# Two attention layers, a selected-expert feed-forward and a channel mix

A Trainium2 kernel in raw Bass, and a series of changes to it. Each change is traced through the code, then its result is given.

The kernel takes 32 blocks of 256 tokens by 128 channels, held in `x_sb`, through attention, an expert feed-forward and a channel mix. Each attention layer gives every engine its own queue of steps, and on every engine but sync a step walks positions 0 to NPOS - 1 while handling different stages of several blocks. Queries and keys are split into three bfloat16 parts in `parts`, with the remainder in one `resid` buffer, stored to a DRAM scratch and loaded back as stacked rows for the score matmuls. Attention buffers mostly rotate two or four deep by block number. Counted semaphores such as `qk_ready`, `part_rounded`, `part_taken`, `parts_ready` and `parts_stored` order one engine's reads and writes against another's.

## The inputs

The reference program's inputs, by name, type and shape:

~~~text
L0_attn_x: float32 [32, 256, 128]
L0_attn_w_in: float32 [384, 128]
L0_attn_b_in: float32 [384]
L0_attn_w_out: float32 [128, 128]
L0_attn_b_out: float32 [128]
L0_ffn_W_base: float32 [128, 128]
L0_ffn_b_base: float32 [128]
L0_ffn_Wd1: float32 [8, 128, 32]
L0_ffn_bd1: float32 [8, 32]
L0_ffn_Wd2: float32 [8, 32, 128]
L0_ffn_bd2: float32 [8, 128]
L0_ffn_Wa_down: float32 [8, 128, 64]
L0_ffn_ba_down: float32 [8, 64]
L0_ffn_Wa_up: float32 [8, 64, 128]
L0_ffn_ba_up: float32 [8, 128]
L1_attn_W_attn: float32 [128, 384]
L1_attn_W_proj: float32 [128, 128]
L1_ffn_W_r: float32 [128, 128]
L1_ffn_W_k: float32 [128, 128]
L1_ffn_W_v: float32 [128, 128]
L1_ffn_mu_r: float32 [128]
L1_ffn_mu_k: float32 [128]
~~~

## The kernel

This version passes the check below. Parts that the changes do not touch are left out, as marked.

~~~python
import concourse.bass as bass
from concourse import mybir
from contextlib import ExitStack
F32, BF16, U32 = mybir.dt.float32, mybir.dt.bfloat16, mybir.dt.uint32
ALU, ACT, AX = mybir.AluOpType, mybir.ActivationFunctionType, mybir.AxisListType
NB, T, D = 32, 256, 128
P = 128
NT = T // P
H, HD = 16, 8
NPART = 3
KROWS = NPART * NPART * HD
MROWS = NPART
NBUF = 3
EPS = 1e-5
class Seq:
    def __init__(self, const, turn=None, per_turn=0):
        self.const, self.turn, self.per_turn = const, turn, per_turn
    def __add__(self, k):
        return Seq(self.const + k, self.turn, self.per_turn)
    def __sub__(self, k):
        return self + -k
    def times(self, n, more=0):
        value = self.const * n + more
        return value if self.turn is None else self.turn * (self.per_turn * n) + value
def live(b):
    return b.turn is not None or 0 <= b.const < NB
def begun(b):
    return b.turn is not None or b.const >= 0
def upto(b, per=1, more=None):
    if b.turn is None and b.const >= NB:
        b, more = Seq(NB - 1), None
    return b.times(per, per if more is None else more)
# ... lines 33 to 35 left out
def run_steps(eng, step, first, last, behind=2, ahead=3, nbuf=NBUF):
    n = (NB - ahead - behind) // nbuf * nbuf
    for s in range(first, behind):
        step(Seq(s), s % nbuf)
    with eng.Fori(0, n // nbuf) as i:
        for k in range(nbuf):
            step(Seq(behind + k, i, nbuf), (behind + k) % nbuf)
    for s in range(behind + n, last + 1):
        step(Seq(s), s % nbuf)
def attention(nc, name, x_sb, x_loaded, w, causal):
    NBUF = 4
# ... lines 47 to 60 left out
    NA, NBC, NG = len(a_chunks), len(b_chunks), len(group_last)
    NP = 6 if causal else 8
    assert NBC % NP == 0 and NA % 2 == 0 and NBC % 2 == 0
    group_of = [next(g for g in range(NG) if group_last[g] >= c) for c in range(NBC)]
    LATE, PV_LATE = 4, 3
    NPOS = NBC + LATE
    at = [group_last[g] + LATE + PV_LATE for g in range(NG)]
    pv_now = [[g for g in range(NG) if at[g] == p] for p in range(NPOS)]
    pv_before = [[g for g in range(NG) if at[g] == NPOS + p] for p in range(NPOS)]
    TRANSPOSE_X, OUT_1, DEN, INVERT, SPREAD, RECIP_T, NORMALISE = 1, 3, 4, 5, 7, 9, 10
    if causal:
        PROJECT_Q, PROJECT_K, ROPE, PROJECT_V, VALUE = 2, 3, (3, 4), 6, 7
        MOVE_QK, ROUND1, REST1, ROUND2, REST2 = 4, 8, 9, 10, 11
        STATS, RSTD, SPLIT_MAX, OUT_PROJECT, UPDATE, CENTRE = 8, 10, 13, 13, 14, 13
    else:
        PROJECT_Q, PROJECT_K, ROPE, PROJECT_V, VALUE = 3, 3, (4, 4), 5, 6
        MOVE_QK, ROUND1, REST1, ROUND2, REST2 = 4, 5, 6, 8, 9
        STATS, RSTD, SPLIT_MAX, OUT_PROJECT, UPDATE, CENTRE = 13, 15, 16, 17, 18, 17
    OUT_0 = at[NG // 2 - 1] + 1
    scratch = nc.dram_tensor(f"{name}_scratch", (NBUF, 3 * NPART - 1, P, T), BF16).ap()
    ctx = ExitStack()
    with ctx:
        def sb(nm, shape, dt=F32):
            return ctx.enter_context(nc.sbuf_tensor(f"{name}_{nm}", shape, dt))
        def sem(nm):
            return ctx.enter_context(nc.semaphore(f"{name}_{nm}"))
# ... lines 87 to 108 left out
        def bank(nm):
            return ctx.enter_context(nc.psum_tensor(f"{name}_{nm}", [P, 512], F32))
# ... lines 111 to 141 left out
        NSTACK = 2
        apart = sem("apart")
        block = ctx.enter_context(nc.Block())
        @block.sync
        def _(sp):
            def step(s, r):
                b, n = s + 3, (r + 3) % NBUF
                if live(b):
                    sp.wait_ge(parts_ready, upto(b))
                    sp.sem_inc(apart, 1)
                    if begun(b - NBUF):
                        sp.wait_ge(b_scored, upto(b - NBUF, NBC))
                        sp.sem_inc(apart, 1)
                    for slot, first, count in ((0, 0, 2 * NPART), (2 * NPART, NPART, NPART - 1)):
                        sp.dma_start(scratch[n, slot:slot + count, :, :].rearrange("a p t -> p a t"),
                                     parts[:, n % 2, first:first + count, :]).then_inc(parts_stored, 16)
                    sp.wait_ge(parts_stored, b.times(32, 32))
                    sp.sem_inc(apart, 1)
                    if begun(b - 1):
                        sp.wait_ge(stacks_loaded, upto(b - 1, 16 * NSTACK))
                        sp.sem_inc(apart, 1)
                    sp.dma_start(qstack[0:KROWS, n, :], stack_rows(n, 0)).then_inc(stacks_loaded, 16)
                    sp.dma_start(kstack[0:KROWS, n, :], stack_rows(n, 1)).then_inc(stacks_loaded, 16)
                b, n = s + 1, (r + 1) % NBUF
                if live(b):
                    sp.wait_ge(maxT_ready, upto(b))
                    sp.sem_inc(apart, 1)
                    dst = qstack[KROWS:KROWS + MROWS, n, :].rearrange("p (h t) -> p h t", h=H)
                    sp.dma_start(dst, maxT[:, n, :]).then_inc(maxrow_loaded, 16)
            sp.wait_ge(consts_set, 4)
            run_steps(sp, step, -3, NB - 2, ahead=4, nbuf=NBUF)
        @block.gpsimd
        def _(pool):
            nc.gpsimd.memset(kstack[64:P, :, :], 1.0).then_inc(consts_set, 1)
            pool.wait_ge(consts_set, 1)
            nc.gpsimd.memset(vpad[:, :, :, :], 0.0).then_inc(consts_set, 1)
            pool.wait_ge(consts_set, 2)
            pairs = vpad[:, :, :, :].rearrange("p n t (g u) -> p (n t) g u", u=64)
            nc.gpsimd.memset(pairs[:, :, :, 8:16], 1.0).then_inc(consts_set, 1)
            nc.gpsimd.memset(pairs[:, :, :, 56:64], 1.0).then_inc(consts_set, 1)
            def mask(b, c):
                region, ab, kt, groups, q0 = b_chunks[c]
                pool.wait_ge(exp_done, upto(b, NBC, c + 1))
                pool.sem_inc(apart, 1)
                n = len(groups)
                tile = probs[:, c % NP, :].rearrange("p (g q) -> p g q", g=n)[:, :, 0:P]
                nc.gpsimd.affine_select(out=tile, in_=tile, compare_op=ALU.is_ge, fill=0.0, base=0,
                                        pattern=[[0, n], [1, P]], channel_multiplier=-1)\
                    .then_inc(probs_ready, 1)
            def rope_sum(s, r, i):
                b, n = s + 3, (r + 3) % NBUF
                if live(b):
                    pool.wait_ge(qk_moved, upto(b, 2, i + 1))
                    nc.gpsimd.tensor_tensor(qk[:, n % 2, i, :], roped[:, i, 0, :], roped[:, i, 1, :], ALU.add)\
                        .then_inc(qk_ready, 1)
            def rest1(s, r):
                b, n = s + 3, (r + 3) % NBUF
                if live(b):
                    pool.wait_ge(part_rounded, upto(b, 2, 1))
                    nc.gpsimd.tensor_tensor(resid[:, :, :], qk[:, n % 2, :, :], parts[:, n % 2, 0::NPART, :],
                                            ALU.subtract).then_inc(part_taken, 1)
            def rest2(s, r):
                b, n = s + 3, (r + 3) % NBUF
                if live(b):
                    pool.wait_ge(part_rounded, upto(b, 2))
                    nc.gpsimd.tensor_tensor(parts[:, n % 2, 2::NPART, :], resid[:, :, :],
                                            parts[:, n % 2, 1::NPART, :], ALU.subtract).then_inc(parts_ready, 1)
            def inverse_spread(s, r):
                b, n = s + 4, r
                if live(b):
                    pool.wait_ge(meanvar_done, upto(b, NT))
                    pool.sem_inc(apart, 1)
                    nc.gpsimd.tensor_scalar(vareps[:, n, :], meanvar[:, n, :, 1], EPS, None, ALU.add).then_inc(vareps_done, 1)
                    pool.wait_ge(vareps_done, b.times(1, 1))
                    pool.sem_inc(apart, 1)
                    nc.gpsimd.tensor_tensor(rstd[:, n, :], vareps[:, n, :], w["neghalf"][:, 0:NT], ALU.pow)\
                        .then_inc(rstd_done, 1)
            def split_max(s, r):
                b, n = s + 1, (r + 1) % NBUF
                if not live(b):
                    return
                pool.wait_ge(a_maxed, upto(b, NA))
                pool.sem_inc(apart, 1)
                m = [mparts[:, n, :, i, :] for i in range(NPART)]
                src = negmax[:, n, :, :]
                nc.gpsimd.tensor_copy(m[0], src).then_inc(msplit_step, 1)
                pool.wait_ge(msplit_step, b.times(3, 1))
                pool.sem_inc(apart, 1)
                nc.gpsimd.tensor_tensor(mresid[:, :, :], src, m[0], ALU.subtract).then_inc(msplit_step, 1)
                pool.wait_ge(msplit_step, b.times(3, 2))
                pool.sem_inc(apart, 1)
                nc.gpsimd.tensor_copy(m[1], mresid[:, :, :]).then_inc(msplit_step, 1)
                pool.wait_ge(msplit_step, b.times(3, 3))
                pool.sem_inc(apart, 1)
                nc.gpsimd.tensor_tensor(m[2], mresid[:, :, :], m[1], ALU.subtract).then_inc(mparts_ready, 1)
            def step(s, r):
                for p in range(NPOS):
                    if causal and p >= LATE and live(s):
                        mask(s, p - LATE)
                    for i in range(2):
                        if causal and p == ROPE[i] + 1:
                            rope_sum(s, r, i)
                    if p == REST1:
                        rest1(s, r)
                    if p == REST2:
                        rest2(s, r)
                    if p == RSTD:
                        inverse_spread(s, r)
                    if p == SPLIT_MAX:
                        split_max(s, r)
            run_steps(pool, step, -4, NB, ahead=4, nbuf=NBUF)
        @block.scalar
        def _(act):
            def move_out(b, n, region):
                if live(b):
                    act.wait_ge(pv_done, upto(b, NG, (region + 1) * NG // 2))
                    nc.scalar.activation(outT[:, n % 2, region * T:(region + 1) * T], bank_o[region][:, 0:T],
                                         ACT.Copy).then_inc(out_moved, 1)
            def exponential(s, r, c):
                if live(s):
# ... lines 262 to 264 left out
                    else:
                        if begun(s - 1):
                            act.wait_ge(pv_done, upto(s - 1, NG, group_of[c - NP + NBC] + 1))
                    nc.scalar.activation(probs[:, c % NP, :], bank_b[c % 2][:, :], ACT.Exp)\
                        .then_inc(exp_done, 1)
            def step(s, r):
                b, n = s + 3, (r + 3) % NBUF
                for p in range(NPOS):
                    if p == TRANSPOSE_X and live(b):
                        act.wait_ge(xnT_in_m0, upto(b))
                        nc.scalar.activation(xnT[:, n % 2, :], m0[:, 0:T], ACT.Copy).then_inc(xnT_ready, 1)
                    if p == OUT_1:
                        move_out(s - 1, (r - 1) % NBUF, 1)
                    if p >= LATE:
                        exponential(s, r, p - LATE)
                    if p == MOVE_QK and live(b) and not causal:
                        act.wait_ge(q_in_m1, upto(b))
                        nc.scalar.activation(qk[:, n % 2, 0, :], m1[:, 0:T], ACT.Identity,
                                             bias=w["bq_scaled"][:, :], scale=float(HD) ** -0.5).then_inc(qk_ready, 1)
                        nc.scalar.activation(qk[:, n % 2, 1, :], m1[:, T:2 * T], ACT.Identity, bias=w["bk"][:, :])\
                            .then_inc(qk_ready, 1)
                    if p == VALUE and live(b) and causal:
                        act.wait_ge(v_in_psum, upto(b))
                        for t in range(NT):
                            dst = strided_pairs(vpad[:, n, t, :].rearrange("p (g u) -> p g u", u=64))
                            src = m0[:, t * P:(t + 1) * P].rearrange("p (g a d) -> p g a d", a=2, d=HD)
                            nc.scalar.activation(dst, src, ACT.Copy).then_inc(v_ready, 1)
                    if p == ROUND1 and live(b):
                        act.wait_ge(qk_ready, upto(b, 2))
                        if begun(b - 2):
                            act.wait_ge(parts_stored, upto(b - 2, 32))
                        nc.scalar.activation(parts[:, n % 2, 0::NPART, :], qk[:, n % 2, :, :], ACT.Copy)\
                            .then_inc(part_rounded, 1)
                    if p == ROUND2 and live(b):
                        act.wait_ge(part_taken, upto(b))
                        nc.scalar.activation(parts[:, n % 2, 1::NPART, :], resid[:, :, :], ACT.Copy)\
                            .then_inc(part_rounded, 1)
                    if p == SPREAD and live(s - 1):
                        act.wait_ge(recip_done, upto(s - 1))
                        if begun(s - 2):
                            act.wait_ge(recip_in_o1, upto(s - 2))
                        ap = recip[:, (r - 1) % 2, :]
                        each16 = bass.AP(ap.tensor, ap.offset, [*[list(x) for x in ap.ap], [0, 16]])
                        nc.scalar.activation(recip16[:, :, :].rearrange("p a (h c) -> p (a h) c", c=16), each16,
                                             ACT.Copy).then_inc(recip_spread, 1)
                    if p == OUT_0:
                        move_out(s, r, 0)
                b, n = s + 1, (r + 1) % NBUF
                if live(b):
                    act.wait_ge(maxT_in_m0, upto(b))
                    nc.scalar.activation(maxT[:, n, :], maxT_ps, ACT.Copy).then_inc(maxT_ready, 1)
            run_steps(act, step, -3, NB, ahead=4, nbuf=NBUF)
        @block.vector
        def _(dve):
            def maxima(b, n, c):
                if live(b):
                    qt, heads, keys = a_chunks[c]
                    dve.wait_ge(a_scored, upto(b, NA, c + 1))
                    nc.vector.tensor_reduce(
                        out=negmax[:, n, qt, heads[0]:heads[-1] + 1],
                        in_=bank_a[c % 2][:, :].rearrange("p (h k) -> p h k", k=keys),
                        axis=AX.X, op=ALU.max, negate=True).then_inc(a_maxed, 1)
            def spread(s, r):
                b, n = s + 4, r
                if live(b):
# ... lines 330 to 334 left out
                    for t in range(NT):
                        nc.vector.bn_aggr(meanvar[:, n, t, :], stats[:, n, t, :]).then_inc(meanvar_done, 1)
            def centre(s, r):
                b, n = s + 4, r
                if live(b):
# ... lines 340 to 342 left out
                    for t in range(NT):
                        nc.vector.tensor_scalar(xn[:, n % 2, t, :], x_sb[:, bass.ds(b.times(T, t * P), P)],
                                                meanvar[:, n, t, 0:1], rstd[:, n, t:t + 1],
                                                ALU.subtract, ALU.mult).then_inc(xn_done, 1)
            def rope(s, r, i):
                b = s + 3
                if live(b) and causal:
                    dve.wait_ge((q_in_m1, k_in_m0)[i], upto(b))
                    if begun(b - 1):
                        dve.wait_ge(qk_ready, upto(b - 1, 2))
                    nc.vector.tensor_tensor(roped[:, i, :, :], (m1, m0)[i][:, :].rearrange("p (a t) -> p a t", a=2),
                                            w["rope"][:, i, :, :], ALU.mult).then_inc(qk_moved, 1)
            def value(s, r):
                b, n = s + 3, (r + 3) % NBUF
                if live(b) and not causal:
                    dve.wait_ge(v_in_psum, upto(b))
                    for t in range(NT):
                        dst = strided_pairs(vpad[:, n, t, :].rearrange("p (g u) -> p g u", u=64))
                        src = m0[:, t * P:(t + 1) * P].rearrange("p (g a d) -> p g a d", a=2, d=HD)
                        bias = w["bv"][:, :].rearrange("p (g a d) -> p g a d", a=2, d=HD)
                        nc.vector.tensor_tensor(dst, src, bias, ALU.add).then_inc(v_ready, 1)
            def invert(s, r):
                b, n = s - 1, (r - 1) % NBUF
# ... lines 366 to 373 left out
            def update(s, r):
                b = s - 1
                if live(b):
                    dve.wait_ge(y_in_psum, upto(b))
                    tile = x_sb[:, bass.ds(b.times(T), T)]
                    nc.vector.tensor_tensor(tile, m1[:, 0:T], tile, ALU.add).then_inc(x_updated, 1)
            def step(s, r):
                for p in range(NPOS):
                    for i in range(2):
                        if causal and p == ROPE[i]:
                            rope(s, r, i)
                    if p == INVERT:
                        invert(s, r)
                    if p < NA:
                        maxima(s + 1, (r + 1) % NBUF, p)
                    if p == VALUE:
                        value(s, r)
                    if p == NORMALISE:
                        normalise(s, r)
                    if p == UPDATE:
                        update(s, r)
                    if p == STATS:
                        spread(s, r)
                    if p == CENTRE:
                        centre(s, r)
            dve.wait_ge(consts_set, 4)
            if x_loaded is not None:
                dve.wait_ge(x_loaded, 32)
            run_steps(dve, step, -4, NB, ahead=4, nbuf=NBUF)
        @block.tensor
        def _(pe):
# ... lines 405 to 469 left out
            def transpose_x(s, r):
                b, n = s + 3, (r + 3) % NBUF
                if live(b):
# ... lines 473 to 475 left out
                    if begun(s):
                        pe.wait_ge(maxT_ready, upto(s))
                    for t in range(NT):
                        last = nc.tensor.transpose(m0[:, t * P:(t + 1) * P], xn[:, n % 2, t, :], w["ident"][:, :])
                    last.then_inc(xnT_in_m0, 1)
            def project_q(s, r):
                b, n = s + 3, (r + 3) % NBUF
                if live(b):
# ... lines 484 to 487 left out
                    nc.tensor.matmul(m1[:, T:2 * T], w["wqrot" if causal else "wk"][:, :], xnT[:, n % 2, :],
                                     start=True, stop=True).then_inc(q_in_m1, 1)
            def project_k(s, r):
                b, n = s + 3, (r + 3) % NBUF
                if live(b) and causal:
                    nc.tensor.matmul(m0[:, 0:T], w["wk"][:, :], xnT[:, n % 2, :], start=True, stop=True)
                    nc.tensor.matmul(m0[:, T:2 * T], w["wkrot"][:, :], xnT[:, n % 2, :],
                                     start=True, stop=True).then_inc(k_in_m0, 1)
            def project_v(s, r):
                b, n = s + 3, (r + 3) % NBUF
                if live(b):
                    if causal:
                        pe.wait_ge(qk_moved, upto(b, 2))
                    for t in range(NT):
                        last = nc.tensor.matmul(m0[:, t * P:(t + 1) * P], xnT[:, n % 2, t * P:(t + 1) * P],
                                                w["wv"][:, :], start=True, stop=True)
                    last.then_inc(v_in_psum, 1)
            def pick_den(s, r):
                b, n = s - 1, (r - 1) % NBUF
# ... lines 507 to 524 left out
            def project_out(s, r):
                b, n = s - 1, (r - 1) % NBUF
                if live(b):
                    pe.wait_ge(normed, upto(b))
                    pe.wait_ge(qk_moved if causal else qk_ready, upto(s + 3, 2))
                    for t in range(NT):
                        for region in range(2):
# ... lines 532 to 536 left out
            def transpose_max(s, r):
                b, n = s + 1, (r + 1) % NBUF
                if live(b):
# ... lines 540 to 542 left out
                    for t in range(NT):
                        last = nc.tensor.transpose(
                            maxT_ps[:, t * P:(t + 1) * P],
                            mparts[:, n, t, :, :].rearrange("p a h -> p (a h)"), w["ident_bf"][:, :])
                    last.then_inc(maxT_in_m0, 1)
            def step(s, r):
                for p in range(NPOS):
                    if p == TRANSPOSE_X:
                        transpose_x(s, r)
                    if p == PROJECT_Q:
                        project_q(s, r)
                    if p == PROJECT_K:
                        project_k(s, r)
                    if p == PROJECT_V:
                        project_v(s, r)
                    if p == DEN:
                        pick_den(s, r)
                    if p == RECIP_T:
                        spread_recip(s, r)
                    if p == OUT_PROJECT:
                        project_out(s, r)
                    if p < NA:
                        score_a(s + 1, (r + 1) % NBUF, p)
                    if p >= LATE:
                        score_b(s, r, p - LATE)
                    for g in pv_before[p]:
                        weigh(s - 1, (r - 1) % NBUF, g)
                    for g in pv_now[p]:
                        weigh(s, r, g)
                transpose_max(s, r)
            pe.wait_ge(consts_set, 4)
            run_steps(pe, step, -3, NB, ahead=4, nbuf=NBUF)
def expert_ffn(nc, x_sb, w, wa_down, ba_down, wa_up, ba_up):
    NBF = 5
    E, HE, R = 8, 32, 64
    XC, OC, H1C, HXW = P, 2 * P, 2 * P + 1, 3 * P + 1
    MC = 2 * P + 1
    ctx = ExitStack()
    with ctx:
        def sb(nm, shape, dt=F32):
            return ctx.enter_context(nc.sbuf_tensor(f"f0_{nm}", shape, dt))
        def sem(nm):
            return ctx.enter_context(nc.semaphore(f"f0_{nm}"))
# ... lines 586 to 602 left out
        def bank(nm):
            return ctx.enter_context(nc.psum_tensor(f"f0_{nm}", [P, 512], F32))
# ... lines 605 to 617 left out
        NCONST = 2
# ... lines 619 to 622 left out
        def _(sp):
            for n in range(NBF):
                sp.dma_start(wu_sel[R + 1:R + 2, n, :], w["b_base_dram"]).then_inc(base_loaded, 16)
            sp.wait_ge(base_loaded, 16 * NBF)
            def step(s, n):
                if not live(s):
                    return
                sp.wait_ge(expert_known, upto(s))
                sp.sem_inc(apart, 1)
                if begun(s - NBF):
                    sp.wait_ge(y_in_psum, upto(s - NBF))
                    sp.sem_inc(apart, 1)
                e = sp.value_load(best_at[0:1, n, 0:1], min_val=0, max_val=E - 1)
                sp.dma_start(wd_sel[:, n, :], wa_down[bass.ds(e * D, D), :]).then_inc(adapter_loaded[n], 16)
                sp.dma_start(bd_sel[:, n, :], ba_down[bass.ds(e * R, R), :]).then_inc(adapter_loaded[n], 16)
                sp.dma_start(wu_sel[0:R, n, :], wa_up[bass.ds(e * R, R), :]).then_inc(adapter_loaded[n], 16)
                sp.dma_start(wu_sel[R:R + 1, n, :], ba_up[bass.ds(e, 1), :]).then_inc(adapter_loaded[n], 16)
            steps(sp, step, 0, NB - 1)
        @block.gpsimd
        def _(pool):
            nc.gpsimd.memset(hx[:, :, :, OC:OC + 1], 1.0).then_inc(consts_set, 1)
            pool.wait_ge(consts_set, 1)
            nc.gpsimd.memset(hidT[R:R + 2, :, :], 1.0).then_inc(consts_set, 1)
            def step(s, n):
                b, n = s + 2, (n + 2) % NBF
                if live(b):
                    pool.wait_ge(meanvar_done, upto(b, NT))
                    pool.sem_inc(apart, 1)
                    nc.gpsimd.tensor_scalar(vareps[:, n, :], meanvar[:, n, :, 1], EPS, None, ALU.add)\
                        .then_inc(vareps_done, 1)
                    pool.wait_ge(vareps_done, upto(b))
                    nc.gpsimd.tensor_tensor(rstd[:, n, :], vareps[:, n, :], w["neghalf"][:, 0:NT], ALU.pow)\
                        .then_inc(rstd_done, 1)
            steps(pool, step, -2, NB - 3)
        @block.scalar
        def _(act):
            def step(s, r):
                b, n = s + 1, (r + 1) % NBF
                if live(b):
                    act.wait_ge(xnT_in_psum, upto(b))
                    nc.scalar.activation(xnT[:, n, :], ps_x[:, 0:T], ACT.Copy, accum_out=xsum[:, n:n + 1])\
                        .then_inc(xnT_ready, 1)
                b, n = s - 2, (r - 2) % NBF
                if live(b):
                    act.wait_ge(down_in_psum, upto(b))
                    nc.scalar.activation(hidT[0:R, n, :], ps_d[0:R, 0:T], ACT.Relu, bias=bd_sel[:, n, :])\
                        .then_inc(hid_ready, 1)
                b, n = s + 1, (r + 1) % NBF
                if live(b):
                    act.wait_ge(h_biased, upto(b))
                    if begun(b - NBF):
                        act.wait_ge(moments_in_psum, upto(b - NBF, 2))
                    for t in range(NT):
                        ap = hx[:, n, t, 0:P]
                        dims = [list(x) for x in ap.ap]
                        dst = bass.AP(ap.tensor, ap.offset, [dims[0], [H1C, 2], dims[1]])
                        nc.scalar.activation(dst, hpre[:, n, t, :].rearrange("p (g h) -> p g h", g=2),
                                             ACT.Relu).then_inc(h_ready, 1)
            act.wait_ge(consts_set, NCONST)
            steps(act, step, -1, NB + 1)
        @block.vector
        def _(dve):
            def norm(s, r):
                b, n = s + 2, (r + 2) % NBF
                if live(b):
# ... lines 688 to 692 left out
                    for t in range(NT):
                        nc.vector.bn_aggr(meanvar[:, n, t, :], stats[:, n, t, :]).then_inc(meanvar_done, 1)
            def centre(s, r):
                b, n = s + 2, (r + 2) % NBF
                if live(b):
                    dve.wait_ge(rstd_done, upto(b))
                    if begun(b - NBF):
                        dve.wait_ge(moments_in_psum, upto(b - NBF, 2))
                    for t in range(NT):
                        nc.vector.tensor_scalar(hx[:, n, t, XC:XC + D], x_sb[:, bass.ds(b.times(T, t * P), P)],
                                                meanvar[:, n, t, 0:1], rstd[:, n, t:t + 1],
                                                ALU.subtract, ALU.mult).then_inc(xn_done, 1)
            def step(s, r):
                if live(s):
                    dve.wait_ge(moments_in_psum, upto(s, 2))
                    for g in range(2):
                        nc.vector.tensor_tensor_reduce(
                            out=weighed[:, r, g, :], in0=ps_g[g][:, 0:MC], in1=w["moment_weights"][:, g, :],
                            scale=1.0, scalar=0.0, op0=ALU.mult, op1=ALU.add,
                            accum_out=rowloss[:, r, g:g + 1]).then_inc(moments_weighed, 1)
                norm(s, r)
                b, n = s + 1, (r + 1) % NBF
                if live(b):
                    dve.wait_ge(h_in_psum, upto(b))
                    nc.vector.tensor_tensor(hpre[:, n, :, :], ps_h[:, :].rearrange("p (t h) -> p t h", t=NT),
                                            w["bd1"][:, :, :], ALU.add).then_inc(h_biased, 1)
                centre(s, r)
                if live(s):
                    dve.wait_ge(loss_in_psum, upto(s))
                    nc.vector.tensor_copy(negloss[:, r, :], ps_l[0:1, 0:E]).then_inc(loss_moved, 1)
                    dve.wait_ge(loss_moved, upto(s))
                    dve.sem_inc(apart, 1)
                    nc.vector.max(best8[:, r, :], negloss[:, r, :]).then_inc(best_found, 1)
# ... lines 726 to 730 left out
                if live(b):
                    dve.wait_ge(y_in_psum, upto(b))
                    tile = x_sb[:, bass.ds(b.times(T), T)]
                    nc.vector.tensor_tensor(tile, ps_y[:, 0:T], tile, ALU.add).then_inc(x_updated, 1)
            dve.wait_ge(consts_set, NCONST)
            steps(dve, step, -2, NB + 1)
        @block.tensor
        def _(pe):
            def step(s, r):
# ... lines 740 to 783 left out
                if live(s):
# ... lines 785 to 792 left out
                    nc.tensor.matmul(ps_l[0:1, 0:E], w["ones"][0:1, 0:1], w["neg_bias_loss"][:, :],
                                     start=False, stop=True).then_inc(loss_in_psum, 1)
            pe.wait_ge(consts_set, NCONST)
            steps(pe, step, -1, NB + 1)
def channel_mix(nc, x_sb, w, out):
    ctx = ExitStack()
    with ctx:
        def sb(nm, shape, dt=F32):
            return ctx.enter_context(nc.sbuf_tensor(f"f1_{nm}", shape, dt))
        def sem(nm):
            return ctx.enter_context(nc.semaphore(f"f1_{nm}"))
        def bank(nm):
            return ctx.enter_context(nc.psum_tensor(f"f1_{nm}", [P, 512], F32))
# ... lines 806 to 832 left out
        def _(sp):
            def step(s, r):
                b = s - 1
                if live(b):
                    sp.wait_ge(result_ready, upto(b))
                    sp.sem_inc(apart, 1)
                    src = x_sb[:, bass.ds(b.times(T), T)].rearrange("p (t d) -> p t d", t=NT)
                    sp.dma_start(out_v[:, bass.ds(b.times(NT), NT), :], src).then_inc(stored, 16)
            steps(sp, step, 1, NB)
            sp.wait_ge(stored, 16 * NB)
        @block.gpsimd
        def _(pool):
            nc.gpsimd.memset(xnT[:, :, 0:1], 0.0).then_inc(consts_set, 1)
            def step(s, r):
                b, n = s + 1, (r + 1) % NBUF
                if live(b):
                    pool.wait_ge(xnT_ready, upto(b))
                    nc.gpsimd.tensor_tensor(delta[:, n, :], xnT[:, n, 1:1 + T], xnT[:, n, 0:T], ALU.subtract)\
                        .then_inc(delta_ready, 1)
                b, n = s + 2, (r + 2) % NBUF
                if live(b):
                    pool.wait_ge(meanvar_done, upto(b, NT))
                    pool.sem_inc(apart, 1)
                    nc.gpsimd.tensor_scalar(vareps[:, n, :], meanvar[:, n, :, 1], EPS, None, ALU.add)\
                        .then_inc(vareps_done, 1)
                    pool.wait_ge(vareps_done, upto(b))
                    nc.gpsimd.tensor_tensor(rstd[:, n, :], vareps[:, n, :], w["neghalf"][:, 0:NT], ALU.pow)\
                        .then_inc(rstd_done, 1)
            steps(pool, step, -2, NB)
        @block.scalar
        def _(act):
            def step(s, r):
                b, n = s + 1, (r + 1) % NBUF
                if live(b):
                    act.wait_ge(xnT_in_psum, upto(b))
                    nc.scalar.activation(xnT[:, n, 1:1 + T], ps_x[:, 0:T], ACT.Copy).then_inc(xnT_ready, 1)
                if live(s):
                    act.wait_ge(k_in_psum, upto(s))
                    nc.scalar.activation(relu_k[:, r, :], ps_k[:, 0:T], ACT.Relu).then_inc(relu_ready, 1)
                    act.wait_ge(r_in_psum, upto(s))
                    nc.scalar.activation(tanh_r[:, r, :], ps_r[:, 0:T], ACT.Tanh, scale=0.5)\
                        .then_inc(tanh_ready, 1)
                    act.wait_ge(relu_ready, upto(s))
                    nc.scalar.activation(k_act[:, r, :], relu_k[:, r, :], ACT.Square).then_inc(k_ready, 1)
            act.wait_ge(consts_set, 1)
            steps(act, step, -1, NB)
        @block.vector
        def _(dve):
            def step(s, r):
# ... lines 882 to 891 left out
                if live(b):
                    dve.wait_ge(v_in_psum, upto(b))
                    nc.vector.scalar_tensor_tensor(out=gated[:, n, :], in0=tanh_r[:, n, :], scalar=1.0,
                                                   in1=ps_v[:, 0:T], op0=ALU.add, op1=ALU.mult)\
                        .then_inc(gated_ready, 1)
                b, n = s + 1, (r + 1) % NBUF
                if live(b):
                    dve.wait_ge(delta_ready, upto(b))
                    for i, mu in enumerate(("mu_r", "mu_k")):
                        nc.vector.scalar_tensor_tensor(out=mixed[:, n, i, :], in0=delta[:, n, :],
                                                       scalar=w[mu][:, :], in1=xnT[:, n, 0:T],
                                                       op0=ALU.mult, op1=ALU.add).then_inc(mixed_ready, 1)
                b, n = s + 2, (r + 2) % NBUF
                if live(b):
                    dve.wait_ge(rstd_done, upto(b))
                    for t in range(NT):
                        nc.vector.tensor_scalar(xn[:, n, t, :], x_sb[:, bass.ds(b.times(T, t * P), P)],
                                                meanvar[:, n, t, 0:1], rstd[:, n, t:t + 1],
                                                ALU.subtract, ALU.mult).then_inc(xn_done, 1)
                b, n = s - 1, (r - 1) % NBUF
                if live(b):
                    dve.wait_ge(gated_ready, upto(b))
                    tile = x_sb[:, bass.ds(b.times(T), T)]
                    nc.vector.scalar_tensor_tensor(out=tile, in0=gated[:, n, :], scalar=0.5, in1=tile,
                                                   op0=ALU.mult, op1=ALU.add).then_inc(result_ready, 1)
            steps(dve, step, -2, NB)
        @block.tensor
        def _(pe):
            def step(s, r):
                b, n = s + 1, (r + 1) % NBUF
                if live(b):
                    pe.wait_ge(xn_done, upto(b, NT))
                    if begun(b - 1):
                        pe.wait_ge(xnT_ready, upto(b - 1))
                    for t in range(NT):
                        last = nc.tensor.transpose(ps_x[:, t * P:(t + 1) * P], xn[:, n, t, :], w["ident"][:, :])
                    last.then_inc(xnT_in_psum, 1)
                if live(s):
                    pe.wait_ge(mixed_ready, upto(s, 2))
                    if begun(s - 1):
                        pe.wait_ge(relu_ready, upto(s - 1))
                    nc.tensor.matmul(ps_k[:, 0:T], w["w_kT"][:, :], mixed[:, r, 1, :], start=True, stop=True)\
                        .then_inc(k_in_psum, 1)
                    if begun(s - 1):
                        pe.wait_ge(tanh_ready, upto(s - 1))
                    for t in range(NT):
                        last = nc.tensor.matmul(ps_r[:, t * P:(t + 1) * P], mixed[:, r, 0, t * P:(t + 1) * P],
                                                w["w_rT"][:, :], start=True, stop=True)
                    last.then_inc(r_in_psum, 1)
                b, n = s - 1, (r - 1) % NBUF
                if live(b):
                    pe.wait_ge(k_ready, upto(b))
                    if begun(b - 1):
                        pe.wait_ge(gated_ready, upto(b - 1))
                    for t in range(NT):
                        last = nc.tensor.matmul(ps_v[:, t * P:(t + 1) * P], k_act[:, n, t * P:(t + 1) * P],
                                                w["w_vT"][:, :], start=True, stop=True)
                    last.then_inc(v_in_psum, 1)
            pe.wait_ge(consts_set, 1)
            steps(pe, step, -1, NB)
def transformer_kernel(nc, a, out):
    E, HE = 8, 32
    ctx = ExitStack()
    with ctx:
        def sb(nm, shape, dt=F32):
            return ctx.enter_context(nc.sbuf_tensor(nm, shape, dt))
        x_sb = sb("x_sb", [P, NB * NT * D])
        x_loaded = ctx.enter_context(nc.semaphore("x_loaded"))
# ... lines 960 to 976 left out
        with inner:
            bd2T_sq = inner.enter_context(nc.sbuf_tensor("bd2T_sq", [P, E], F32))
            w2b2 = inner.enter_context(nc.sbuf_tensor("w2b2", [P, 2, E], F32))
            w2b2_sum = inner.enter_context(nc.sbuf_tensor("w2b2_sum", [P, 2], F32))
            ps = [inner.enter_context(nc.psum_tensor(f"setup{i}", [P, 512], F32)) for i in range(4)]
            loaded, squared, products, tables = (inner.enter_context(nc.semaphore(nm)) for nm in
# ... lines 983 to 997 left out
            def _(sp):
                for dst, src in loads[0::2]:
                    sp.dma_start(dst, src).then_inc(loaded, 16)
                sp.dma_start(x_t[:, 0:first, :], x_v[:, 0:first, :]).then_inc(x_loaded, 16)
                sp.dma_start(x_t[:, first:, :], x_v[:, first:, :]).then_inc(x_loaded, 16)
            @block.scalar
            def _(act):
                for dst, src in loads[1::2]:
                    act.dma_start(dst, src).then_inc(loaded, 16)
            @block.vector
            def _(dve):
                dve.wait_ge(loaded, 16 * len(loads))
                nc.vector.tensor_tensor(bd2T_sq[:, :], w["bd2T"][:, :], w["bd2T"][:, :], ALU.mult)\
                    .then_inc(squared, 1)
                nc.vector.tensor_copy(w["ident_bf"][:, :], w["ident"][:, :])
                for i in range(4):
                    nc.vector.tensor_copy(w["mask"][:, i, :], w["mask_f"][:, :])
                nc.vector.tensor_scalar(w["l0_bq_scaled"][:, :], w["l0_bq"][:, :], float(HD) ** -0.5, None, ALU.mult)
                nc.vector.tensor_scalar(w["neg_expert"][:, :, :], w["expert_of"][:, :, :], -1.0, None, ALU.mult)
                nc.vector.tensor_scalar(w["twice_bd2T"][:, :], w["bd2T"][:, :], 2.0, None, ALU.mult)
                dve.wait_ge(products, 1)
                nc.vector.tensor_scalar(w["neg_bias_loss"][:, :], ps[3][0:1, 0:E], -float(T), None, ALU.mult)
                for g in range(2):
                    gram, cross, ones = ((0, P, 2 * P), (P + 1, 0, P))[g]
                    mw = w["moment_weights"]
                    nc.vector.tensor_tensor(mw[:, g, gram:gram + P], ps[g][:, 0:P], w["block_mask"][:, :], ALU.mult)
                    nc.vector.tensor_scalar(mw[:, g, cross:cross + P], w["wd2"][:, g, :], -2.0, None, ALU.mult)
                    nc.vector.tensor_tensor(w2b2[:, g, :], ps[2][:, g * E:(g + 1) * E], w["expert_of"][:, g, :],
                                            ALU.mult).then_inc(tables, 1)
                    dve.wait_ge(tables, 2 * g + 1)
                    nc.vector.tensor_reduce(out=w2b2_sum[:, g:g + 1], in_=w2b2[:, g, :], axis=AX.X, op=ALU.add)\
                        .then_inc(tables, 1)
                    dve.wait_ge(tables, 2 * g + 2)
                    nc.vector.tensor_scalar(mw[:, g, ones:ones + 1], w2b2_sum[:, g:g + 1], 2.0, None, ALU.mult)
            @block.tensor
            def _(pe):
                pe.wait_ge(loaded, 16 * len(loads))
                for g in range(2):
                    w2T = w["wd2T"][:, g * P:(g + 1) * P]
                    nc.tensor.matmul(ps[g][:, 0:P], w2T, w2T, start=True, stop=True)
                    nc.tensor.matmul(ps[2][:, g * E:(g + 1) * E], w2T, w["bd2T"][:, :], start=True, stop=True)
                pe.wait_ge(squared, 1)
                nc.tensor.matmul(ps[3][0:1, 0:E], w["ones"][:, :], bd2T_sq[:, :], start=True, stop=True)\
                    .then_inc(products, 1)
# ... lines 1042 to 1048 left out
def kernel(**inputs):
# ... lines 1050 to 1053 left out
    E, HE = 8, 32
# ... lines 1055 to 1101 left out
    for name, v in arr.items():
        v = np.ascontiguousarray(v)
        arrays[f"in_{name}_dram"] = v
        aps[name] = nc.dram_tensor(f"in_{name}_dram", v.shape, mybir.dt.from_np(v.dtype), kind="ExternalInput").ap()
    out = nc.dram_tensor("out_0_dram", (NB * T, D), F32, kind="ExternalOutput").ap()
# ... lines 1107 to 1110 left out
~~~

## The check

Each version is built for the chip and then run in the instruction-level simulator with its race detector on. The run must end, and the outputs must be finite and agree with the reference within bounds. A version can fail by a data race (a PSUM bank conflict among them), a semaphore race, a deadlock, NaN or inf, wrong values, a read of memory that it has not written, or a refusal by the build. The simulator fills memory that was never written with NaN and refuses most reads of bytes that still belong to an earlier tile.

## Change 1, to the kernel above

~~~diff
--- before.py
+++ after.py
@@ -67,14 +67,15 @@
     at = [group_last[g] + LATE + PV_LATE for g in range(NG)]
     pv_now = [[g for g in range(NG) if at[g] == p] for p in range(NPOS)]
     pv_before = [[g for g in range(NG) if at[g] == NPOS + p] for p in range(NPOS)]
-    TRANSPOSE_X, OUT_1, DEN, INVERT, SPREAD, RECIP_T, NORMALISE = 1, 3, 4, 5, 7, 9, 10
+    TRANSPOSE_X, OUT_1, DEN, INVERT, SPREAD, RECIP_T, NORMALISE = 1, 3, 4, 5, 6, 9, 10
+    ROUND2, REST2 = 2, 3
     if causal:
-        PROJECT_Q, PROJECT_K, ROPE, PROJECT_V, VALUE = 2, 3, (3, 4), 6, 7
-        MOVE_QK, ROUND1, REST1, ROUND2, REST2 = 4, 8, 9, 10, 11
+        PROJECT_Q, PROJECT_K, ROPE, ROPE_SUM, PROJECT_V, VALUE = 2, 3, (3, 4), 5, 6, 7
+        MOVE_QK, ROUND1, REST1 = 4, 10, 12
         STATS, RSTD, SPLIT_MAX, OUT_PROJECT, UPDATE, CENTRE = 8, 10, 13, 13, 14, 13
     else:
-        PROJECT_Q, PROJECT_K, ROPE, PROJECT_V, VALUE = 3, 3, (4, 4), 5, 6
-        MOVE_QK, ROUND1, REST1, ROUND2, REST2 = 4, 5, 6, 8, 9
+        PROJECT_Q, PROJECT_K, ROPE, ROPE_SUM, PROJECT_V, VALUE = 3, 3, (4, 4), 5, 5, 6
+        MOVE_QK, ROUND1, REST1 = 4, 12, 13
         STATS, RSTD, SPLIT_MAX, OUT_PROJECT, UPDATE, CENTRE = 13, 15, 16, 17, 18, 17
     OUT_0 = at[NG // 2 - 1] + 1
     scratch = nc.dram_tensor(f"{name}_scratch", (NBUF, 3 * NPART - 1, P, T), BF16).ap()
@@ -145,7 +146,7 @@
         @block.sync
         def _(sp):
             def step(s, r):
-                b, n = s + 3, (r + 3) % NBUF
+                b, n = s + 2, (r + 2) % NBUF
                 if live(b):
                     sp.wait_ge(parts_ready, upto(b))
                     sp.sem_inc(apart, 1)
@@ -188,12 +189,6 @@
                 nc.gpsimd.affine_select(out=tile, in_=tile, compare_op=ALU.is_ge, fill=0.0, base=0,
                                         pattern=[[0, n], [1, P]], channel_multiplier=-1)\
                     .then_inc(probs_ready, 1)
-            def rope_sum(s, r, i):
-                b, n = s + 3, (r + 3) % NBUF
-                if live(b):
-                    pool.wait_ge(qk_moved, upto(b, 2, i + 1))
-                    nc.gpsimd.tensor_tensor(qk[:, n % 2, i, :], roped[:, i, 0, :], roped[:, i, 1, :], ALU.add)\
-                        .then_inc(qk_ready, 1)
             def rest1(s, r):
                 b, n = s + 3, (r + 3) % NBUF
                 if live(b):
@@ -201,7 +196,7 @@
                     nc.gpsimd.tensor_tensor(resid[:, :, :], qk[:, n % 2, :, :], parts[:, n % 2, 0::NPART, :],
                                             ALU.subtract).then_inc(part_taken, 1)
             def rest2(s, r):
-                b, n = s + 3, (r + 3) % NBUF
+                b, n = s + 2, (r + 2) % NBUF
                 if live(b):
                     pool.wait_ge(part_rounded, upto(b, 2))
                     nc.gpsimd.tensor_tensor(parts[:, n % 2, 2::NPART, :], resid[:, :, :],
@@ -236,19 +231,16 @@
                 nc.gpsimd.tensor_tensor(m[2], mresid[:, :, :], m[1], ALU.subtract).then_inc(mparts_ready, 1)
             def step(s, r):
                 for p in range(NPOS):
+                    if p == SPLIT_MAX:
+                        split_max(s, r)
                     if causal and p >= LATE and live(s):
                         mask(s, p - LATE)
-                    for i in range(2):
-                        if causal and p == ROPE[i] + 1:
-                            rope_sum(s, r, i)
-                    if p == REST1:
+                    if p == REST1 and not causal:
                         rest1(s, r)
-                    if p == REST2:
+                    if p == REST2 and not causal:
                         rest2(s, r)
                     if p == RSTD:
                         inverse_spread(s, r)
-                    if p == SPLIT_MAX:
-                        split_max(s, r)
             run_steps(pool, step, -4, NB, ahead=4, nbuf=NBUF)
         @block.scalar
         def _(act):
@@ -295,9 +287,9 @@
                             act.wait_ge(parts_stored, upto(b - 2, 32))
                         nc.scalar.activation(parts[:, n % 2, 0::NPART, :], qk[:, n % 2, :, :], ACT.Copy)\
                             .then_inc(part_rounded, 1)
-                    if p == ROUND2 and live(b):
-                        act.wait_ge(part_taken, upto(b))
-                        nc.scalar.activation(parts[:, n % 2, 1::NPART, :], resid[:, :, :], ACT.Copy)\
+                    if p == ROUND2 and live(s + 2):
+                        act.wait_ge(part_taken, upto(s + 2))
+                        nc.scalar.activation(parts[:, (r + 2) % 2, 1::NPART, :], resid[:, :, :], ACT.Copy)\
                             .then_inc(part_rounded, 1)
                     if p == SPREAD and live(s - 1):
                         act.wait_ge(recip_done, upto(s - 1))
@@ -352,6 +344,24 @@
                         dve.wait_ge(qk_ready, upto(b - 1, 2))
                     nc.vector.tensor_tensor(roped[:, i, :, :], (m1, m0)[i][:, :].rearrange("p (a t) -> p a t", a=2),
                                             w["rope"][:, i, :, :], ALU.mult).then_inc(qk_moved, 1)
+            def rope_sum(s, r):
+                b, n = s + 3, (r + 3) % NBUF
+                if live(b) and causal:
+                    dve.wait_ge(qk_moved, upto(b, 2))
+                    nc.vector.tensor_tensor(qk[:, n % 2, :, :], roped[:, :, 0, :], roped[:, :, 1, :], ALU.add)\
+                        .then_inc(qk_ready, 2)
+            def rest1(s, r):
+                b, n = s + 3, (r + 3) % NBUF
+                if live(b):
+                    dve.wait_ge(part_rounded, upto(b, 2, 1))
+                    nc.vector.tensor_tensor(resid[:, :, :], qk[:, n % 2, :, :], parts[:, n % 2, 0::NPART, :],
+                                            ALU.subtract).then_inc(part_taken, 1)
+            def rest2(s, r):
+                b, n = s + 2, (r + 2) % NBUF
+                if live(b):
+                    dve.wait_ge(part_rounded, upto(b, 2))
+                    nc.vector.tensor_tensor(parts[:, n % 2, 2::NPART, :], resid[:, :, :],
+                                            parts[:, n % 2, 1::NPART, :], ALU.subtract).then_inc(parts_ready, 1)
             def value(s, r):
                 b, n = s + 3, (r + 3) % NBUF
                 if live(b) and not causal:
@@ -390,6 +400,12 @@
                         value(s, r)
                     if p == NORMALISE:
                         normalise(s, r)
+                    if p == ROPE_SUM:
+                        rope_sum(s, r)
+                    if p == REST1 and causal:
+                        rest1(s, r)
+                    if p == REST2 and causal:
+                        rest2(s, r)
                     if p == UPDATE:
                         update(s, r)
                     if p == STATS:
~~~

The change moves the causal rotary sum and remainder subtractions from gpsimd to vector, and runs the second rounding, last remainder and scratch store one step later. Two things are to be checked: whether `parts_stored` protects each `parts` slot until its store has read it, and whether each `rest1` overwrites `resid` only after the previous block's `rest2` has finished reading it, in both layers.

`ROUND1` rewrites slot b % 2 after `act.wait_ge(parts_stored, upto(b - 2, 32))`, a count of 32(b - 1). A store is two DMAs of 16, and sync waits `b.times(32, 32)` before the next block. Block b - 2, the slot's last holder, has therefore been read out. The slot's other writers follow `ROUND1` through `part_taken` and `part_rounded`.

With `causal` true, vector issues `rest2` at position 3 and `rest1` at 12. Between them `rope_sum` waits for the `rope` of position 4, queued behind `rest2` on a FIFO engine, so that read is over.

With `causal` false, gpsimd issues `rest2` at 3 and `rest1` at 13 with nothing between. In step -2 these are blocks 0 and 1. `rest1` waits `part_rounded` at 3, scalar's `ROUND1` of block 1; no wait on that path asks for `parts_ready` of block 0. The write to `resid` is unordered against `rest2`'s read: a data race. By the Trainium skill's GPSIMD page each core takes its own 16 partitions of both in turn, so on a chip the read should still come first.

Verdict: it fails with a data race.

Result: the version failed with a data race.

~~~text
RaceCondition: Single-core race (core 0)
WRITE(a0_resid) without proper synchronization with prior op READ(a0_resid) which is Pool instruction #15, but this WRITE is only synchronized with Pool instructions through #14.
Prior Instruction I-379 :  PL TensorTensor wait:S[a0_part_rounded]>=2 out=[dt.bfloat16@a0_parts_set+512:[[3072, 128], [768, 2], [1, 256]]] in=[dt.float32@a0_resid_set:[[512, 128], [1, 512]], dt.bfloat16@a0_parts_set+256:[[3072, 128], [768, 2], [1, 256]]] op=AluOpType.subtract  update:S[a0_parts_ready]++1
Current Instruction I-381 :  PL TensorTensor wait:S[a0_part_rounded]>=3 out=[dt.float32@a0_resid_set:[[512, 128], [1, 512]]] in=[dt.float32@a0_qk_set+512:[[1024, 128], [1, 512]], dt.bfloat16@a0_parts_set+1536:[[3072, 128], [768, 2], [1, 256]]] op=AluOpType.subtract  update:S[a0_part_taken]++1
~~~

## Change 2, to the kernel above

~~~diff
--- before.py
+++ after.py
@@ -67,14 +67,15 @@
     at = [group_last[g] + LATE + PV_LATE for g in range(NG)]
     pv_now = [[g for g in range(NG) if at[g] == p] for p in range(NPOS)]
     pv_before = [[g for g in range(NG) if at[g] == NPOS + p] for p in range(NPOS)]
-    TRANSPOSE_X, OUT_1, DEN, INVERT, SPREAD, RECIP_T, NORMALISE = 1, 3, 4, 5, 7, 9, 10
+    TRANSPOSE_X, OUT_1, DEN, INVERT, SPREAD, RECIP_T, NORMALISE = 1, 3, 4, 5, 6, 9, 10
+    ROUND2, REST2 = 2, 3
     if causal:
-        PROJECT_Q, PROJECT_K, ROPE, PROJECT_V, VALUE = 2, 3, (3, 4), 6, 7
-        MOVE_QK, ROUND1, REST1, ROUND2, REST2 = 4, 8, 9, 10, 11
+        PROJECT_Q, PROJECT_K, ROPE, ROPE_SUM, PROJECT_V, VALUE = 2, 3, (3, 4), 5, 6, 7
+        MOVE_QK, ROUND1, REST1 = 4, 10, 12
         STATS, RSTD, SPLIT_MAX, OUT_PROJECT, UPDATE, CENTRE = 8, 10, 13, 13, 14, 13
     else:
-        PROJECT_Q, PROJECT_K, ROPE, PROJECT_V, VALUE = 3, 3, (4, 4), 5, 6
-        MOVE_QK, ROUND1, REST1, ROUND2, REST2 = 4, 5, 6, 8, 9
+        PROJECT_Q, PROJECT_K, ROPE, ROPE_SUM, PROJECT_V, VALUE = 3, 3, (4, 4), 5, 5, 6
+        MOVE_QK, ROUND1, REST1 = 4, 12, 13
         STATS, RSTD, SPLIT_MAX, OUT_PROJECT, UPDATE, CENTRE = 13, 15, 16, 17, 18, 17
     OUT_0 = at[NG // 2 - 1] + 1
     scratch = nc.dram_tensor(f"{name}_scratch", (NBUF, 3 * NPART - 1, P, T), BF16).ap()
@@ -145,7 +146,7 @@
         @block.sync
         def _(sp):
             def step(s, r):
-                b, n = s + 3, (r + 3) % NBUF
+                b, n = s + 2, (r + 2) % NBUF
                 if live(b):
                     sp.wait_ge(parts_ready, upto(b))
                     sp.sem_inc(apart, 1)
@@ -188,20 +189,16 @@
                 nc.gpsimd.affine_select(out=tile, in_=tile, compare_op=ALU.is_ge, fill=0.0, base=0,
                                         pattern=[[0, n], [1, P]], channel_multiplier=-1)\
                     .then_inc(probs_ready, 1)
-            def rope_sum(s, r, i):
-                b, n = s + 3, (r + 3) % NBUF
-                if live(b):
-                    pool.wait_ge(qk_moved, upto(b, 2, i + 1))
-                    nc.gpsimd.tensor_tensor(qk[:, n % 2, i, :], roped[:, i, 0, :], roped[:, i, 1, :], ALU.add)\
-                        .then_inc(qk_ready, 1)
             def rest1(s, r):
                 b, n = s + 3, (r + 3) % NBUF
                 if live(b):
+                    if begun(b - 1):
+                        pool.wait_ge(parts_ready, upto(b - 1))
                     pool.wait_ge(part_rounded, upto(b, 2, 1))
                     nc.gpsimd.tensor_tensor(resid[:, :, :], qk[:, n % 2, :, :], parts[:, n % 2, 0::NPART, :],
                                             ALU.subtract).then_inc(part_taken, 1)
             def rest2(s, r):
-                b, n = s + 3, (r + 3) % NBUF
+                b, n = s + 2, (r + 2) % NBUF
                 if live(b):
                     pool.wait_ge(part_rounded, upto(b, 2))
                     nc.gpsimd.tensor_tensor(parts[:, n % 2, 2::NPART, :], resid[:, :, :],
@@ -236,19 +233,16 @@
                 nc.gpsimd.tensor_tensor(m[2], mresid[:, :, :], m[1], ALU.subtract).then_inc(mparts_ready, 1)
             def step(s, r):
                 for p in range(NPOS):
+                    if p == SPLIT_MAX:
+                        split_max(s, r)
                     if causal and p >= LATE and live(s):
                         mask(s, p - LATE)
-                    for i in range(2):
-                        if causal and p == ROPE[i] + 1:
-                            rope_sum(s, r, i)
-                    if p == REST1:
+                    if p == REST1 and not causal:
                         rest1(s, r)
-                    if p == REST2:
+                    if p == REST2 and not causal:
                         rest2(s, r)
                     if p == RSTD:
                         inverse_spread(s, r)
-                    if p == SPLIT_MAX:
-                        split_max(s, r)
             run_steps(pool, step, -4, NB, ahead=4, nbuf=NBUF)
         @block.scalar
         def _(act):
@@ -295,9 +289,9 @@
                             act.wait_ge(parts_stored, upto(b - 2, 32))
                         nc.scalar.activation(parts[:, n % 2, 0::NPART, :], qk[:, n % 2, :, :], ACT.Copy)\
                             .then_inc(part_rounded, 1)
-                    if p == ROUND2 and live(b):
-                        act.wait_ge(part_taken, upto(b))
-                        nc.scalar.activation(parts[:, n % 2, 1::NPART, :], resid[:, :, :], ACT.Copy)\
+                    if p == ROUND2 and live(s + 2):
+                        act.wait_ge(part_taken, upto(s + 2))
+                        nc.scalar.activation(parts[:, (r + 2) % 2, 1::NPART, :], resid[:, :, :], ACT.Copy)\
                             .then_inc(part_rounded, 1)
                     if p == SPREAD and live(s - 1):
                         act.wait_ge(recip_done, upto(s - 1))
@@ -352,6 +346,24 @@
                         dve.wait_ge(qk_ready, upto(b - 1, 2))
                     nc.vector.tensor_tensor(roped[:, i, :, :], (m1, m0)[i][:, :].rearrange("p (a t) -> p a t", a=2),
                                             w["rope"][:, i, :, :], ALU.mult).then_inc(qk_moved, 1)
+            def rope_sum(s, r):
+                b, n = s + 3, (r + 3) % NBUF
+                if live(b) and causal:
+                    dve.wait_ge(qk_moved, upto(b, 2))
+                    nc.vector.tensor_tensor(qk[:, n % 2, :, :], roped[:, :, 0, :], roped[:, :, 1, :], ALU.add)\
+                        .then_inc(qk_ready, 2)
+            def rest1(s, r):
+                b, n = s + 3, (r + 3) % NBUF
+                if live(b):
+                    dve.wait_ge(part_rounded, upto(b, 2, 1))
+                    nc.vector.tensor_tensor(resid[:, :, :], qk[:, n % 2, :, :], parts[:, n % 2, 0::NPART, :],
+                                            ALU.subtract).then_inc(part_taken, 1)
+            def rest2(s, r):
+                b, n = s + 2, (r + 2) % NBUF
+                if live(b):
+                    dve.wait_ge(part_rounded, upto(b, 2))
+                    nc.vector.tensor_tensor(parts[:, n % 2, 2::NPART, :], resid[:, :, :],
+                                            parts[:, n % 2, 1::NPART, :], ALU.subtract).then_inc(parts_ready, 1)
             def value(s, r):
                 b, n = s + 3, (r + 3) % NBUF
                 if live(b) and not causal:
@@ -390,6 +402,12 @@
                         value(s, r)
                     if p == NORMALISE:
                         normalise(s, r)
+                    if p == ROPE_SUM:
+                        rope_sum(s, r)
+                    if p == REST1 and causal:
+                        rest1(s, r)
+                    if p == REST2 and causal:
+                        rest2(s, r)
                     if p == UPDATE:
                         update(s, r)
                     if p == STATS:
~~~

The change moves the causal `rope_sum`, `rest1` and `rest2` to vector, delays `ROUND2`, `REST2` and the scratch store by one step, and adds a `parts_ready` wait to gpsimd's `rest1`. Two things are to be checked: whether every reader of `resid` is finished before either engine's `rest1` rewrites it, and whether `qk_ready`, raised by two at once, still meets every waiter's count.

`resid` has two readers per block: scalar's `ROUND2` and `rest2`. `rest1` of block b waits `part_rounded` at 2b + 1, and increment 2b is `ROUND2` of block b - 1, so scalar has finished. On gpsimd, `pool.wait_ge(parts_ready, upto(b - 1))` asks for b, raised when `rest2` of block b - 1, issued at position 3 of the same step, completes. On vector, `rest2` is at 3 and `rest1` at 12; between them `rope_sum` at 5 waits `qk_moved` for the `rope` of position 4. That `rope` is queued behind `rest2`, and the Trainium skill's PSUM page calls VectorE's queue strict FIFO, so the wait covers the read.

With `causal` true, one `rope_sum` covers both halves and raises `qk_ready` by 2; otherwise scalar's two `MOVE_QK` copies raise 1 each. The printed waits are all even: `ROUND1` at 2b + 2, `rope` at 2b for the block before and, with `causal` false, `project_out` at `upto(s + 3, 2)`. `rope_sum` itself waits for both halves of `roped`, so a jump of two announces finished data.

Verdict: it passes the check.

Result: the version passed the check.

## Change 3, on top of change 2

~~~diff
--- before.py
+++ after.py
@@ -243,6 +243,8 @@
                         rest2(s, r)
                     if p == RSTD:
                         inverse_spread(s, r)
+                    if p == SPLIT_MAX:
+                        split_max(s, r)
             run_steps(pool, step, -4, NB, ahead=4, nbuf=NBUF)
         @block.scalar
         def _(act):
@@ -355,6 +357,8 @@
             def rest1(s, r):
                 b, n = s + 3, (r + 3) % NBUF
                 if live(b):
+                    if begun(b - 1):
+                        dve.wait_ge(parts_ready, upto(b - 1))
                     dve.wait_ge(part_rounded, upto(b, 2, 1))
                     nc.vector.tensor_tensor(resid[:, :, :], qk[:, n % 2, :, :], parts[:, n % 2, 0::NPART, :],
                                             ALU.subtract).then_inc(part_taken, 1)
~~~

The change adds a `split_max` call after `inverse_spread` in gpsimd's position loop, keeping the one at its head, and a `parts_ready` wait in vector's `rest1`. Two things are to be checked: whether vector's `rest1` always waits on a `parts_ready` count that earlier work supplies, and whether `msplit_step` and `mparts_ready` advance per block by the amounts their waiters assume.

Vector's `rest1` in step s handles block s + 3 at position 12 and now waits `parts_ready` at s + 3. Vector's own `rest2` of block s + 2 raises that count at position 3 of the same step, and for block 0 `begun(b - 1)` is false. Earlier work always supplies it.

One `split_max` raises `msplit_step` three times and `mparts_ready` once, and its waits are `b.times(3, 1)`, `b.times(3, 2)` and `b.times(3, 3)`. The step now calls it twice at `SPLIT_MAX` for the same block. At s = -1, b = 0, the first call takes `msplit_step` to 3. The second call issues the copy into `m[0]`, whose increment would be the fourth, then waits for 1. That was met by the first call, so the subtract into `mresid` reads `m[0]` with nothing ordering it after the new copy: a data race in `mparts`.

A second fault is that the second call rewrites `mparts` after `mparts_ready` has announced it, while `transpose_max` may be reading the buffer. The race is met first, since it lies between the second call's own first two instructions.

Verdict: it fails with a data race.

Result: the version failed with a data race.

~~~text
RaceCondition: Single-core race (core 0)
READ(a0_mparts) without proper synchronization with prior op WRITE(a0_mparts) which is Pool instruction #27, but this READ is only synchronized with Pool instructions through #25.
Prior Instruction I-414 :  PL TensorCopy out=[dt.bfloat16@a0_mparts_set:[[384, 128], [48, 2], [1, 16]]] in=[dt.float32@a0_negmax_set:[[128, 128], [1, 32]]]  update:S[a0_msplit_step]++1
Current Instruction I-417 :  PL TensorTensor out=[dt.float32@a0_mresid_set:[[32, 128], [1, 32]]] in=[dt.float32@a0_negmax_set:[[128, 128], [1, 32]], dt.bfloat16@a0_mparts_set:[[384, 128], [48, 2], [1, 16]]] op=AluOpType.subtract  update:S[a0_msplit_step]++1
~~~
